# A change to a kernel

A Trainium2 kernel in raw Bass. Each change is traced through the code before it is run; then its result is given, and at the end why.

## The inputs

From the reference program:

~~~python
kernel_name = 'mk_perceiver_d1_seqx_r4_e1e522'
~~~

The reference program's inputs, by name, type and shape:

~~~text
x: float32 [64, 64, 256]
ctx_768: float32 [64, 256, 192]
L0_xattn_Wv: float32 [128, 256]
L0_xattn_bv: float32 [128]
L0_xattn_Wt: float32 [128, 192]
L0_xattn_bt: float32 [128]
L0_attn_wq: float32 [256, 256]
L0_attn_bq: float32 [256]
L0_attn_wk: float32 [256, 256]
L0_attn_bk: float32 [256]
L0_attn_wv: float32 [256, 256]
L0_attn_bv: float32 [256]
L0_attn_wo: float32 [256, 256]
L0_attn_bo: float32 [256]
L0_ffn_router_w: float32 [256, 14]
L0_ffn_w1: float32 [14, 256, 512]
L0_ffn_b1: float32 [14, 512]
L0_ffn_w2: float32 [14, 512, 256]
L0_ffn_b2: float32 [14, 256]
~~~

## The kernel

This version passes the check below. Parts that the changes do not touch are left out, as marked.

~~~python
from contextlib import ExitStack
import numpy as np
import concourse.bass as bass
from concourse import mybir
F32 = mybir.dt.float32
BF16 = mybir.dt.bfloat16
U32 = mybir.dt.uint32
I32 = mybir.dt.int32
ALU = mybir.AluOpType
ACT = mybir.ActivationFunctionType
AX = mybir.AxisListType
P = 128
B, S, D = 64, 64, 256
SC, DC, H = 256, 192, 128
NH, HD = 16, 16
E, F = 14, 512
NTOK = B * S
NT = NTOK // P
CB = DC - P
NB = NT // 2
CW = 4 * SC + 2 * SC
KC = D // P
FC = F // P
# ... lines 24 to 26 left out
HG = RG // HD
VW = 2 * (HD + 1)
W2N = 16
W2C = E * FC * D // W2N
NSLOT = NTOK // P + E - 1
# ... lines 32 to 37 left out
LN_EPS, ATT_EPS, COS_EPS = 1e-5, 1e-8, 1e-8
ZEROED, CONSTS = 8, 12
LO, HI = 8, 28
RING, RLO, RHI = 8, 12, 28
RESTS = 12
TURN = 4
GROUP = 4
DX = D + E
# ... lines 46 to 48 left out
LOG_SCALE = 2.0 ** -10
def need(engine, semaphore, value, most=None):
    if isinstance(value, int):
        if value <= 0:
            return
        if most is not None:
            value = min(value, most)
    engine.wait_ge(semaphore, value)
def run_steps(engine, step, first, last, lo=LO, hi=HI, turn=TURN):
    for i in range(first, lo):
        step(i, i % turn)
    with engine.Fori(0, (hi - lo) // turn) as n:
        for k in range(turn):
            step(n * turn + (lo + k), (lo + k) % turn)
    for i in range(hi, last):
        step(i, i % turn)
def live(t):
    return not isinstance(t, int) or 0 <= t < NT
def paired(t):
    return not isinstance(t, int) or 0 <= t < NB
def run_slots(engine, step, first, last, used_tab, begin=0):
    run_steps(engine, lambda i, k: step(i, k, (0, EVEN)), begin, EVEN + last, HEAD + 1, EVEN - 4)
# ... lines 71 to 73 left out
            step(i, i % 4, (EVEN, NSLOT))
def within(t, part):
    return not isinstance(t, int) or part[0] <= t < part[1]
def arrivals(t, slot, ring, each):
# ... lines 78 to 85 stand in the diff
            return ctx.enter_context(nc.sbuf_tensor(name, shape, dtype))
        def sem(name):
            return ctx.enter_context(nc.semaphore(name))
        w2_s = sb("w2_s", [P, E * FC * D])
        tok = sb("tok", [P, NT * D])
        ring = sb("ring", [P, 4, KC * F])
        w1_s = ring
# ... lines 93 to 103 stand in the diff
        av_s = sb("av_s", [P, KC, DX])
        wo_s = sb("wo_s", [P, KC, DX])
        woN_s = sb("woN_s", [P, KC, D])
        rt_s = sb("rt_s", [P, KC, E])
        boc_s = sb("boc_s", [P, KC])
        bor_s = sb("bor_s", [P, KC, E])
# ... lines 110 to 115 stand in the diff
        bo_s = sb("bo_s", [P, D])
        b1_s = sb("b1_s", [P, E * FC])
        ident = sb("ident", [P, P])
        ones = sb("ones", [P, P])
        ones16 = sb("ones16", [P, P], BF16)
        before16 = sb("before16", [P, P], BF16)
        mhalf = sb("mhalf", [P, 1])
        eps = sb("eps", [P, 1])
# ... lines 124 to 133 left out
        vT, vsq = (arena[:, 4096 + n * 2 * D:4096 + (n + 1) * 2 * D].rearrange("p (s j) -> p s j", s=2) for n in range(2))
        norm, rnorm, cos = (arena[:, 5120 + n * 4 * SC:5120 + (n + 1) * 4 * SC].rearrange("p (s j) -> p s j", s=2)
# ... lines 136 to 144 left out
        yout = arena[:, 3584:4608].rearrange("p (s j) -> p s j", s=4)
        slot_b2 = arena[:, 0:4 * D].rearrange("p (s j) -> p s j", s=4)
        slot_rec = sb("slot_rec", [P, 4, REC])
# ... lines 148 to 154 stand in the diff
        stats = sb("stats", [P, 2, 6])
        mv = sb("mv", [P, 2, 2, 2])
        mean = sb("mean", [P, NT])
# ... lines 158 to 186 left out
        earlier = sb("earlier", [P, E], BF16)
# ... lines 188 to 213 left out
        psum = ctx.enter_context(nc.psum_tensor("psum", [P, 8 * 512], F32))
        def bank(n, width=512):
            return psum[:, n * 512:n * 512 + width]
        fold = bank(1)[:, 400:400 + 4 * E].rearrange("p (n e) -> p n e", e=E)
        def t_bank(p, b):
# ... lines 219 to 224 stand in the diff
        rec_in = [sem(f"rec_in{n}") for n in range(4)]
        w1_in = [sem(f"w1_in{n}") for n in range(4)]
        b2_in = [sem(f"b2_in{n}") for n in range(4)]
        y_out = [sem(f"y_out{n}") for n in range(4)]
# ... lines 229 to 235 stand in the diff
            o_psum rsum_ok on_ok ov_ok dot_ok coef_ok along_ok of_ok oT_psum oT_ok wo_psum x3_ok
            bo_added stats3_raw stats3_ok vareps3_ok rstd3_ok std_ok l1_ok logit_ok
            csum_psum centre_ok bor_ok fold_psum fold_ok
# ... lines 239 to 243 left out
        s = {n: sem(n) for n in names}
        block = ctx.enter_context(nc.Block())
        @block.sync
        def _(sp):
            rest = [(wq_s[:, :, :], wqT), (wk_s[:, :, :], wkT), (av_s[:, :, 0:D], avT), (wo_s[:, :, 0:D], woT),
                    (rt_s[:, :, :], routerT), (bq_s[:, :], bq), (bk_s[:, :], bk), (b1_s[:, :], b1T),
                    (woN_s[:, :, :], woN), (boc_s[:, :], boc),
                    (bv_s[:, :], bv.broadcast_to([P, D])), (bo_s[:, :], bo.broadcast_to([P, D]))]
            def load_x(i, k):
# ... lines 253 to 258 stand in the diff
                        sp.dma_start(to, source).then_inc(s["consts_in"], 16)
# ... lines 260 to 272 stand in the diff
            sp.dma_start(routed.rearrange("(e r) c -> r e c", r=REGION)[0:P],
                         pad_rec[:, :].unsqueeze(1).broadcast_to([P, E + 1, REC])).then_inc(s["pads_out"], 16)
            sp.wait_ge(s["zeroed"], ZEROED)
            def attention_moves(i, k):
                p = k % 2
                if isinstance(i, int) and i == LO - 1:
                    sp.wait_ge(s["cos_sbuf"], NB)
                if live(i):
                    need(sp, s["s_psum"], i - 1)
                if not isinstance(i, int):
                    sp.dma_start(w2_s[:, bass.ds((i - LO) * W2C, W2C)],
                                 w2[bass.ds(i - LO, 1)].rearrange("o p j -> (o p) j")).then_inc(s["w2_in"], 16)
# ... lines 285 to 296 left out
            sp.wait_ge(s["head_ok"], 2)
            sp.wait_ge(s["pads_out"], 16)
            for r in range(RING):
                sp.wait_ge(rec_out[r], arrivals(HEADT - RING + r, r, RING, 16))
            sp.wait_ge(s["s_psum"], NT - 1)
            def load_slot(i, k, part):
                if isinstance(i, int) and i == HEAD:
                    sp.wait_ge(s["plan_ok"], 3)
                    for r in range(RING):
                        sp.wait_ge(rec_out[r], arrivals(NT - RING + r, r, RING, 16))
                e = sp.value_load(expert_tab[0:1, bass.ds(i, 1)], min_val=0, max_val=E - 1)
                at = sp.value_load(base_tab[0:1, bass.ds(i, 1)], min_val=0, max_val=E * REGION)
                def load_record():
                    need(sp, s["g_y"], i - 3)
                    need(sp, s["g_token"], i - 3)
                    sp.dma_start(slot_rec[:, k, :], routed[bass.ds(at, P), :]).then_inc(rec_in[k], 16)
                def load_w1():
                    need(sp, s["g_hT_psum"], i - 3)
                    sp.dma_start(w1_s[:, k, :], w1[bass.ds(e, 1)].rearrange("o p j -> (o p) j")).then_inc(w1_in[k], 16)
# ... lines 316 to 322 left out
                sp.dma_start(slot_b2[:, k, :], b2[bass.ds(e, 1), :].broadcast_to([P, D])).then_inc(b2_in[k], 16)
                if isinstance(i, int) and i == part[1] - 1:
                    for t in range(i - 3, i + 1):
                        sp.wait_ge(y_out[t % 4], arrivals(t, t % 4, 4, 16))
            run_slots(sp, load_slot, 0, 0, used_tab)
        @block.gpsimd
        def _(pool):
            for tile, value in ((ident, 0.0), (mhalf, -0.5), (eps, LN_EPS), (ones, 1.0)):
                pool.memset(tile[:], value).then_inc(s["first_made"], 1)
            pool.wait_ge(s["first_made"], 4)
            pool.affine_select(out=ident[:, :], in_=ident[:, :], compare_op=ALU.not_equal, fill=1.0, base=0,
                               pattern=[[-1, P]], channel_multiplier=1).then_inc(s["first_made"], 1)
# ... lines 335 to 353 left out
                    pool.wait_ge(s["zeroed"], ZEROED)
                    pool.iota(pad_rec[:, R_TOK:R_TOK + 1].bitcast(U32), [[0, 1]], base=NOWHERE, channel_multiplier=0)\
                        .then_inc(s["consts_made"], 1)
# ... lines 357 to 369 stand in the diff
                    need(pool, s["stats_ok"], b + 1)
                    pool.tensor_tensor(vareps[:, pair], mv[:, 1 - p, :, 1], eps[:, :].broadcast_to([P, 2]), ALU.add)\
                        .then_inc(s["vareps_ok"], 1)
                    pool.tensor_copy(mean[:, pair], mv[:, 1 - p, :, 0])
                    need(pool, s["vareps_ok"], b + 1)
                    pool.tensor_tensor(rstd[:, pair], vareps[:, pair], mhalf[:, :].broadcast_to([P, 2]), ALU.pow)\
                        .then_inc(s["rstd_ok"], 1)
                    need(pool, s["rstd_ok"], b + 1)
                    pool.tensor_tensor(std[:, pair], vareps[:, pair], rstd[:, pair], ALU.mult).then_inc(s["std_ok"], 1)
                if paired(j):
                    need(pool, s["cos_sbuf"], j + 1)
                    both = tok[:, bass.ds(j * 2 * D, 2 * D)]
                    pool.tensor_tensor(both, both, cos[:, q, :], ALU.add).then_inc(s["tok_sum"], 1)
                if isinstance(j, int) and -2 <= j < 6:
                    later_consts(j + 2)
            def attention_step(i, k):
# ... lines 386 to 402 left out
                if live(y):
                    need(pool, s["on_ok"], y + 1)
                    pool.tensor_tensor(ov[:, :], o_n[:, :], v_s[:, (k - 3) % 4, :], ALU.mult).then_inc(s["ov_ok"], 1)
# ... lines 406 to 421 left out
                if live(i):
                    need(pool, s["xn_ok"], i + 1)
                    pool.tensor_tensor(rows(i), rows(i), bo_s[:, :], ALU.add).then_inc(s["bo_added"], 1)
                for x in sent:
                    send(x, x % RING if isinstance(x, int) else (k - 9) % RING)
                if live(i):
                    need(pool, s["val_ok"], i + 1)
                    need(pool, s["vvsum_raw"], i)
                    pool.tensor_tensor(vv[:, :], v_s[:, k % 4, :], v_s[:, k % 4, :], ALU.mult).then_inc(s["vv_ok"], 1)
                return send
            run_steps(pool, context_step, -4, NB - 1, 6, 10)
            pool.wait_ge(s["consts_in"], 16 * RESTS)
# ... lines 434 to 439 left out
            def expert_step(i, k, part):
# ... lines 441 to 444 left out
                if within(t, part):
# ... lines 446 to 448 left out
                    pool.tensor_tensor(token_of[:, r, :], slot_rec[:, r, R_TOK:R_TOK + 1].bitcast(U32), zero_u[:, :],
                                       ALU.add).then_inc(s["g_token"], 1)
                if not within(i, part):
                    return
                if isinstance(i, int) and i == HEAD:
                    for n in range(HEAD - 3, HEAD):
                        pool.wait_ge(y_out[n % 4], arrivals(n, n % 4, 4, 16))
# ... lines 456 to 474 left out
        def _(dve):
            dve.wait_ge(s["first_made"], 5)
            def ones_of_values():
                dve.wait_ge(s["zeroed"], ZEROED)
                for q in range(2):
                    for b in range(2):
                        dve.memset(vd[0:S, q, b, :, HD:HD + 1], 1.0).then_inc(s["vd_ones"], 1)
# ... lines 482 to 499 stand in the diff
                    for h in range(2):
# ... lines 501 to 512 stand in the diff
                    for h in range(2):
# ... lines 514 to 544 stand in the diff
                    dve.wait_ge(s["fold_psum"], 1)
                    dve.tensor_copy(wo_s[:, :, D:DX], fold[:, 1:1 + KC, :]).then_inc(s["fold_ok"], 1)
                    dve.tensor_copy(lbias[:, :], fold[:, 3, :]).then_inc(s["fold_ok"], 1)
                    dve.wait_ge(s["fold_ok"], 2)
# ... lines 549 to 556 stand in the diff
                t, u, y, w, z = i + 1, i - 1, i - 3, i - 4, i - 5
                if "tile" not in parts:
                    u = y = w = NT
                r = (k - 4) % RING
# ... lines 561 to 565 left out
                done = slice(k % RING, k % RING + GROUP)
# ... lines 567 to 578 left out
                if live(w):
# ... lines 580 to 583 left out
                    dve.tensor_tensor(rec[:, r, 0:D], bank(6, D), rows(w), ALU.add).then_inc(s["x3_ok"], 1)
# ... lines 585 to 600 left out
                def normalise(t, p):
                    if isinstance(t, int):
                        need(dve, s["std_ok"], t // 2 + 1 if t < RLO else NB)
                    need(dve, s["xT_psum"], t - 1)
                    dve.tensor_scalar(xn[:, p, :], rows(t), mean[:, bass.ds(t, 1)], rstd[:, bass.ds(t, 1)],
                                      ALU.subtract, ALU.mult).then_inc(s["xn_ok"], 1)
# ... lines 607 to 630 left out
                if settle:
                    need(dve, s["ranked_ok"], of_last)
                    dve.tensor_reduce(rank[:, :], ranked[:, :, :], AX.X, ALU.add).then_inc(s["rank_ok"], GROUP)
# ... lines 634 to 637 left out
                if live(y):
                    need(dve, s["dot_ok"], y + 1)
                    need(dve, s["rvv_ok"], y + 1)
                    dve.tensor_tensor(coef[:, :], dot[:, :], rvv[:, (k - 3) % 4, :], ALU.mult).then_inc(s["coef_ok"], 1)
# ... lines 642 to 644 left out
                if settle:
                    need(dve, s["esum_ok"], of_last)
                    dve.tensor_tensor(earlier[:, :], earlier[:, :], esum[:, :], ALU.add).then_inc(s["earlier_ok"], GROUP)
# ... lines 648 to 661 left out
                if live(i):
                    need(dve, s["val_psum"], i + 1)
                    need(dve, s["along_ok"], i - 3)
                    dve.tensor_tensor(v_s[:, k % 4, :], bank(6, D), bv_s[:, :], ALU.add).then_inc(s["val_ok"], 1)
                if "finish" in aside:
                    aside["finish"]()
                if live(y):
                    need(dve, s["along_ok"], y + 1)
                    need(dve, s["oT_psum"], y - 1)
                    dve.tensor_tensor(o_f[:, (k - 3) % 2, :], o_n[:, :], along[:, :], ALU.subtract).then_inc(s["of_ok"], 1)
# ... lines 672 to 797 left out
            def normalise_slot(t, r):
                need(dve, rec_in[r], arrivals(t, r, 4, 16))
                need(dve, s["g_xT_psum"], t - 1)
                dve.tensor_scalar(xg[:, r % 2, :], slot_rec[:, r, 0:D], slot_rec[:, r, R_MEAN:R_MEAN + 1],
                                  slot_rec[:, r, R_RSTD:R_RSTD + 1], ALU.subtract, ALU.mult).then_inc(s["g_xg"], 1)
            def finish_slot(u, r):
# ... lines 804 to 806 left out
                dve.tensor_tensor(ysum[:, p, :], bank(2 + p, D), slot_b2[:, r, :], ALU.add).then_inc(s["g_ysum"], 1)
# ... lines 808 to 810 left out
                dve.scalar_tensor_tensor(yout[:, r, :], ysum[:, p, :], slot_rec[:, r, R_PROB:R_PROB + 1],
                                         slot_rec[:, r, 0:D], ALU.mult, ALU.add).then_inc(s["g_y"], 1)
# ... lines 813 to 852 left out
        @block.scalar
        def _(act):
            act.dma_start(wt_s[:, :, :], wtT).then_inc(s["wt_in"], 16)
# ... lines 856 to 880 stand in the diff
                    need(act, s["t_psum"], t + 1)
# ... lines 882 to 887 stand in the diff
                act.activation(probT[:, p, :], psum[:, 1024:2048], ACT.Copy).then_inc(s["pT_ok"], 1)
            def route_exponents(z):
                need(act, s["lcs_ok"], z + 1)
                need(act, s["lsum_ok"], z - 3)
                act.activation(expl[:, :, :], lcs[:, :, :], ACT.Exp).then_inc(s["expl_ok"], GROUP)
            def copy_output(y, q):
                need(act, s["oT_psum"], y + 1)
                need(act, s["wo_psum"], y - 1)
                act.activation(oT[:, q, :], bank(5, D), ACT.Copy).then_inc(s["oT_ok"], 1)
            def exponentiate(u, q):
                need(act, s["centred"], u + 1)
                act.activation(prob[:, q, :], prob[:, q, :], ACT.Exp, scale=HD ** -0.5).then_inc(s["exp_ok"], 1)
# ... lines 900 to 909 left out
            def attention_step(i, k):
# ... lines 911 to 940 left out
                if live(t):
                    need(act, s["xT_psum"], t + 1)
                    need(act, s["val_psum"], t - 1)
                    act.activation(xnT[:, 1 - p, :], bank(5, D), ACT.Copy).then_inc(s["xT_ok"], 1)
                if live(i):
                    spread_keys((4, 6)).then_inc(s["kd_ok"], 1)
                if live(u):
# ... lines 948 to 954 stand in the diff
            attention_step(0, 0)
            context_step(NB + 1, NB + 1)
            run_steps(act, attention_step, 1, NT, RLO)
            def copy_slot(t, q):
                need(act, s["g_xT_psum"], t + 1)
                need(act, s["g_hT_psum"], t - 1)
                act.activation(xgT[:, q, :], bank(4, D), ACT.Copy).then_inc(s["g_xT"], 1)
            def gelu_slot(i, p, e):
                need(act, s["g_hT_psum"], i + 1)
                need(act, s["g_y_psum"], i - 1)
                for f in range(FC):
                    last = act.activation(hidT[:, p, f * P:(f + 1) * P], bank(p)[:, f * P:(f + 1) * P], ACT.Gelu,
                                          bias=b1_s[:, bass.ds(e * FC + f, 1)])
# ... lines 968 to 1008 left out
            run_slots(act, expert_step, -1, 0, used_tab, LOOSE)
        @block.tensor
        def _(pe):
# ... lines 1012 to 1017 stand in the diff
                mm.then_inc(signal, 1)
            def context_step(i, k):
                t, p, n, u, q = i, k % 2, i + 1, i - 1, (k - 1) % 2
                if paired(t):
# ... lines 1022 to 1024 left out
                    else:
                        need(pe, ctx_in[k], arrivals(t, k, 4, 16))
                    need(pe, s["t_sbuf"], t - 1)
                    pe.matmul(t_bank(p, 0), wt_s[:, 0, :], ctx_in_sb[:, k, 0:2 * SC], start=True, stop=False)
                    if isinstance(i, int) and i == 0:
# ... lines 1030 to 1055 stand in the diff
                if paired(t):
                    for b in range(2):
                        r = slice(b * CB, (b + 1) * CB)
                        mm = pe.matmul(t_bank(p, b), wt_s[r, 1, :], ctx_in_sb[r, k, 4 * SC:CW], start=False, stop=True)
                    mm.then_inc(s["t_psum"], 1)
                if paired(u):
                    need(pe, s["t_sbuf"], u + 1)
                    need(pe, s["cos_sbuf"], u)
                    for b in range(2):
                        h = slice(b * S, (b + 1) * S)
                        pe.matmul(bank(2)[h, :], ones[:, h], tsq[:, q, b * 2 * SC:(b + 1) * 2 * SC], start=True, stop=True)
                    for j in range(2):
                        for b in range(2):
                            h = slice(b * S, (b + 1) * S)
# ... lines 1070 to 1094 stand in the diff
                for n in range(NPAIR):
                    mm = pe.transpose(psum[:, 1024 + n * P:1024 + (n + 1) * P], prob[:, p, n * P:(n + 1) * P],
                                      ident[:, :])
                mm.then_inc(s["pT_psum"], 1)
# ... lines 1099 to 1101 left out
            def rank_group(last):
# ... lines 1103 to 1109 left out
                for back in range(1, GROUP):
                    mm = pe.matmul(rank_ps[:, back:, :], ones16[:, :], onehot[:, 0:GROUP - back, :],
                                   start=False, stop=back == GROUP - 1)
                mm.then_inc(s["rank_psum"], GROUP)
# ... lines 1114 to 1116 left out
            def weigh_values(v, p):
# ... lines 1118 to 1120 left out
                for n in range(NPAIR):
                    for b in range(2):
                        h = slice(b * S, (b + 1) * S)
                        mm = pe.matmul(bank(7)[h, n * VW:(n + 1) * VW], probT[:, p, n * P + b * S:n * P + (b + 1) * S],
                                       vd[:, p, b, n, :], start=True, stop=True)
                mm.then_inc(s["o_psum"], 1)
            def project(y, q):
                need(pe, s["logit_ok"], y)
                need(pe, s["oT_ok"], y + 1)
                for d in range(KC):
                    mm = pe.matmul(bank(6, DX), oT[:, q, d * P:(d + 1) * P], wo_s[:, d, :], start=d == 0,
                                   stop=d == KC - 1)
                mm.then_inc(s["wo_psum"], 1)
            def attention_step(i, k):
                p, t, u, v, y, w = k % 2, i + 1, i - 1, i - 2, i - 3, i - 4
                def scores(c):
                    q = (k - 1) % 2
                    for b in range(2):
                        h = slice(b * S, (b + 1) * S)
                        for g in range(2):
                            r = slice(g * RG, (g + 1) * RG)
                            mm = pe.matmul(bank(g)[h, c * HG * S:(c + 1) * HG * S],
# ... lines 1143 to 1160 left out
                if live(i):
                    need(pe, s["xT_ok"], i + 1)
                    need(pe, s["q_ok"], i)
                    for m, weight in enumerate((wk_s, wq_s)):
                        for c in range(KC):
                            at = (m * KC + c) * P
                            for d in range(KC):
                                mm = pe.matmul(bank(4)[:, at:at + P], weight[:, d, c * P:(c + 1) * P],
                                               xnT[:, p, d * P:(d + 1) * P], start=d == 0, stop=d == KC - 1)
                    mm.then_inc(s["qk_psum"], 1)
# ... lines 1171 to 1173 left out
                if live(i):
                    need(pe, s["l1_ok"], i)
                    need(pe, s["logit_ok"], i - 3)
                    if isinstance(i, int) and i == 0:
                        pe.wait_ge(s["t_sbuf"], NB)
                    for d in range(KC):
                        mm = pe.matmul(bank(6, DX), xnT[:, p, d * P:(d + 1) * P], av_s[:, d, :], start=d == 0,
                                       stop=d == KC - 1)
                    mm.then_inc(s["val_psum"], 1)
# ... lines 1183 to 1208 left out
            pe.wait_ge(s["vnorm_sbuf"], NB)
            attention_step(1, 1)
            pe.wait_ge(s["cos_sbuf"], NB)
# ... lines 1212 to 1214 left out
            def first_layer(i, r):
# ... lines 1216 to 1219 left out
                for f in range(FC):
                    for c in range(KC):
                        mm = pe.matmul(bank(p)[:, f * P:(f + 1) * P], w1_s[:, r, c * F + f * P:c * F + (f + 1) * P],
                                       xgT[:, p, c * P:(c + 1) * P], start=c == 0, stop=c == KC - 1)
                mm.then_inc(s["g_hT_psum"], 1)
# ... lines 1225 to 1228 left out
            def second_layer(u, q, e):
                need(pe, s["g_hT"], u + 1)
                need(pe, s["g_ysum"], u - 1)
                for f in range(FC):
                    mm = pe.matmul(bank(2 + q, D), hidT[:, q, f * P:(f + 1) * P],
                                   w2_s[:, bass.ds(e * (FC * D) + f * D, D)], start=f == 0, stop=f == FC - 1)
                mm.then_inc(s["g_y_psum"], 1)
# ... lines 1236 to 1280 left out
            for n, column in enumerate((slot_e, slot_b)):
                mm = pe.transpose(bank(7)[0:1, n * P:n * P + NSLOT], column[:, :], ident[0:NSLOT, 0:NSLOT])
            mm.then_inc(s["rows_psum"], 1)
# ... lines 1284 to 1299 left out
def columns(a):
    return np.ascontiguousarray(a.reshape(-1, P).T)
def in_order(a):
    n = a.reshape(KC, 2, HG, HD, -1).transpose(1, 0, 2, 3, 4)
    return np.ascontiguousarray(n.reshape(a.shape))
def lay_out(x, ctx_768, L0_xattn_Wv, L0_xattn_bv, L0_xattn_Wt, L0_xattn_bt, L0_attn_wq, L0_attn_bq, L0_attn_wk,
            L0_attn_bk, L0_attn_wv, L0_attn_bv, L0_attn_wo, L0_attn_bo, L0_ffn_router_w, L0_ffn_w1, L0_ffn_b1,
            L0_ffn_w2, L0_ffn_b2):
    w1 = L0_ffn_w1.reshape(E, KC, P, F).transpose(0, 2, 1, 3).reshape(E, P, KC * F)
    w2 = L0_ffn_w2.reshape(E, FC, P, D).transpose(0, 2, 1, 3).reshape(E, P, FC * D)
    ctx = ctx_768.reshape(NB, 2, 2, SC, DC)
# ... lines 1311 to 1316 stand in the diff
        "wtT": np.stack([wt[:P], np.concatenate([wt[P:], wt[P:]])], axis=1),
        "xb": np.concatenate([columns(L0_xattn_bv), columns(L0_xattn_bt)], axis=1),
        "wqT": rows_first(L0_attn_wq.T, KC),
        "wkT": rows_first(L0_attn_wk.T, KC),
        "avT": rows_first(in_order(L0_attn_wv).T, KC),
        "woT": rows_first(in_order(L0_attn_wo.T), KC),
        "bq": columns(L0_attn_bq),
        "bk": columns(L0_attn_bk),
        "bv": in_order(L0_attn_bv).reshape(1, D),
        "bo": np.ascontiguousarray(L0_attn_bo.reshape(1, D)),
        "boc": columns(L0_attn_bo),
# ... lines 1328 to 1344 left out
~~~

## The check

Each version is built for the chip and then run in the instruction-level simulator with its race detector on. The run must end, and the outputs must be finite and agree with the reference within bounds. A version can fail by a data race, a semaphore race, a deadlock, NaN or inf, wrong values, a read of memory that it has not written, or a refusal by the build. The simulator fills memory that was never written with NaN and refuses most reads of bytes that still belong to an earlier tile.

## Change 1, to the kernel above

~~~diff
--- before.py
+++ after.py
@@ -78,8 +78,9 @@
     if isinstance(t, int):
         return each * (t // ring + 1)
     return (t - slot) * (each // ring) + each
-def build(nc, x, ctxT, wvT, wtT, xb, wqT, wkT, avT, woT, bq, bk, bv, bo, boc, woN, routerT, w1, w2, b1T, b2, out):
+def build(nc, x, xT, ctxT, wvT, wtT, xb, wqT, wkT, avT, woT, bq, bk, bv, bo, boc, woN, routerT, w1, w2, b1T, b2, out):
     routed = nc.dram_tensor("routed", ((E + 1) * REGION, REC), F32).ap()
+    deviations = nc.dram_tensor("deviations", (NB, P, 2), F32).ap()
     ctx = ExitStack()
     with ctx:
         def sb(name, shape, dtype=F32):
@@ -93,11 +94,12 @@
         ctx_in_sb = w2_s[:, 0:4 * CW].rearrange("p (s j) -> p s j", s=4)
         tT, tsq = (w2_s[:, 4 * CW + n * 8 * SC:4 * CW + (n + 1) * 8 * SC].rearrange("p (s j) -> p s j", s=2)
                    for n in range(2))
-        pair_xn, pair_xnT = (w2_s[:, 4 * CW + 16 * SC + n * 4 * D:4 * CW + 16 * SC + (n + 1) * 4 * D]
-                             .rearrange("p (s j) -> p s j", s=2) for n in range(2))
+        xT_s = w2_s[:, 4 * CW + 16 * SC:4 * CW + 16 * SC + 8 * D].rearrange("p (s j) -> p s j", s=4)
+        std_b = w2_s[:, 4 * CW + 16 * SC + 8 * D:4 * CW + 16 * SC + 10 * D].rearrange("p (s j) -> p s j", s=2)
         def rows(t):
             return tok[:, bass.ds(t * D, D)]
         wv_s = sb("wv_s", [P, KC, H])
+        wvc_s = sb("wvc_s", [P, KC, H])
         wt_s = sb("wt_s", [P, 2, H])
         wq_s = sb("wq_s", [P, KC, D])
         wk_s = sb("wk_s", [P, KC, D])
@@ -110,6 +112,7 @@
         lbias = sb("lbias", [P, E])
         xb_s = sb("xb_s", [P, 2])
         xbv_s, xbt_s = xb_s[:, 0:1], xb_s[:, 1:2]
+        xbs_s = sb("xbs_s", [P, 1])
         bq_s = sb("bq_s", [P, KC])
         bk_s = sb("bk_s", [P, KC])
         bv_s = sb("bv_s", [P, D])
@@ -148,7 +151,9 @@
         pair_stats = sb("pair_stats", [P, 2, 2, 6])
         pair_mv = sb("pair_mv", [P, 2, 2, 2])
         pair_vareps = sb("pair_vareps", [P, 2, 2])
-        pair_rstd = sb("pair_rstd", [P, 2, 2])
+        pair_rstd = sb("pair_rstd", [P, NT])
+        pair_rvar = sb("pair_rvar", [P, NT])
+        pair_std = sb("pair_std", [P, NT])
         vnorm = sb("vnorm", [P, 2, 2])
         xn = sb("xn", [P, 2, D])
         xnT = sb("xnT", [P, 2, D])
@@ -219,6 +224,8 @@
             return bank(4 + 2 * p + b)
         x_in = [sem(f"x_in{n}") for n in range(4)]
         ctx_in = [sem(f"ctx_in{n}") for n in range(4)]
+        xT_in = [sem(f"xT_in{n}") for n in range(4)]
+        std_in = [sem(f"std_in{n}") for n in range(2)]
         kd_in = [sem(f"kd_in{n}") for n in range(2)]
         swap_in = [sem(f"swap_in{n}") for n in range(2)]
         rec_out = [sem(f"rec_out{n}") for n in range(RING)]
@@ -229,7 +236,7 @@
         names = """
             first_made
             wv_in wt_in xb_in ctx_head_in consts_in zeroed consts_made vd_ones w2_in pads_out
-            a_stats_raw a_stats a_vareps a_rstd a_xn a_xT_psum a_xT t_psum t_sbuf v_psum v_sbuf
+            a_stats_raw a_stats a_vareps a_rstd a_std std_out t_psum t_sbuf v_psum v_sbuf vsq_ok
             vnorm_psum vnorm_sbuf dots_psum norms_kept norms_log norms_inv cos_sbuf tok_sum
             stats_raw stats_ok vareps_ok rstd_ok xn_ok xT_psum xT_ok qk_psum k_ok q_ok
             val_psum val_ok vv_ok vvsum_raw rvv_raw rvv_ok vd_ok kd_ok s_psum smax_ok centred exp_ok pT_psum pT_ok
@@ -253,6 +260,8 @@
                 need(sp, x_in[k], arrivals(i - 4, k, 4, 16))
                 sp.dma_start(tok[:, bass.ds(i * 2 * D, 2 * D)].rearrange("p (j d) -> p j d", j=2),
                              x[bass.ds(i * 2 * P, 2 * P), :].rearrange("(j p) d -> p j d", j=2)).then_inc(x_in[k], 16)
+            def load_xT(i, k):
+                sp.dma_start(xT_s[:, k], xT[bass.ds(i, 1)].rearrange("o p j -> (o p) j")).then_inc(xT_in[k], 16)
             def load_tokens(i, k):
                 if isinstance(i, int) and i == 6:
                     for to, source in rest:
@@ -260,13 +269,17 @@
                 if isinstance(i, int) and i == 0:
                     load_x(0, 0)
                     sp.dma_start(ctx_in_sb[:, 0, 0:2 * SC], ctxT[0, :, 0:2 * SC]).then_inc(s["ctx_head_in"], 16)
+                    load_xT(0, 0)
+                    sp.dma_start(ctx_in_sb[:, 0, 2 * SC:CW], ctxT[0, :, 2 * SC:CW]).then_inc(ctx_in[0], 16)
                     load_x(1, 1)
-                    sp.dma_start(ctx_in_sb[:, 0, 2 * SC:CW], ctxT[0, :, 2 * SC:CW]).then_inc(ctx_in[0], 16)
                 else:
                     need(sp, s["t_psum"], i - 3)
                     sp.dma_start(ctx_in_sb[:, k], ctxT[bass.ds(i, 1)].rearrange("o p j -> (o p) j"))\
                         .then_inc(ctx_in[k], 16)
-                if paired(i + 2):
+                    load_xT(i, k)
+                    if isinstance(i, int) and i < 4:
+                        load_x(i + 1, (k + 1) % 4)
+                if paired(i + 2) and not (isinstance(i, int) and i < 3):
                     load_x(i + 2, (k + 2) % 4)
             run_steps(sp, load_tokens, 0, NB, 8, 12)
             sp.wait_ge(s["consts_made"], CONSTS)
@@ -357,13 +370,18 @@
             def context_step(j, k):
                 n, p, q = j + 4, k % 2, k % 2
                 if paired(n):
+                    pair = bass.ds(n * 2, 2)
                     need(pool, s["a_stats"], n + 1)
-                    pool.tensor_tensor(pair_vareps[:, p], pair_mv[:, p, :, 1], eps[:, :].broadcast_to([P, 2]), ALU.add)\
+                    need(pool, s["a_std"], n - 1)
+                    pool.tensor_scalar(pair_vareps[:, p], pair_mv[:, p, :, 1], LN_EPS, 1.0 / LOG_SCALE, ALU.add, ALU.mult)\
                         .then_inc(s["a_vareps"], 1)
                     need(pool, s["a_vareps"], n + 1)
-                    need(pool, s["a_xn"], n - 1)
-                    pool.tensor_tensor(pair_rstd[:, p], pair_vareps[:, p], mhalf[:, :].broadcast_to([P, 2]), ALU.pow)\
+                    pool.tensor_tensor(pair_rstd[:, pair], pair_vareps[:, p], mhalf[:, :].broadcast_to([P, 2]), ALU.pow)\
                         .then_inc(s["a_rstd"], 1)
+                    need(pool, s["a_rstd"], n + 1)
+                    pool.tensor_tensor(pair_rvar[:, pair], pair_rstd[:, pair], pair_rstd[:, pair], ALU.mult)
+                    pool.tensor_tensor(pair_std[:, pair], pair_vareps[:, p], pair_rstd[:, pair], ALU.mult)\
+                        .then_inc(s["a_std"], 1)
                 b = j - 1
                 if paired(b):
                     pair = bass.ds(b * 2, 2)
@@ -482,18 +500,8 @@
                         dve.memset(vd[S:P, q, b, :, VW - 1:VW], 1.0).then_inc(s["vd_ones"], 1)
                 dve.memset(ends[:, :, :], 0.0).then_inc(s["vd_ones"], 1)
             def context_step(j, k):
-                v, t, n = j + 1, j + 3, j + 4
+                v, n = j + 1, j + 4
                 p, q = (k + 1) % 2, k % 2
-                def normalise():
-                    need(dve, s["a_rstd"], t + 1)
-                    need(dve, s["a_xT_psum"], t - 1)
-                    for h in range(2):
-                        made = dve.tensor_scalar(pair_xn[:, p, h * D:(h + 1) * D], rows(t * 2 + h), pair_mv[:, p, h, 0:1],
-                                                 pair_rstd[:, p, h:h + 1], ALU.subtract, ALU.mult)
-                    made.then_inc(s["a_xn"], 1)
-                opening = isinstance(j, int) and j < 0
-                if paired(t) and opening:
-                    normalise()
                 if paired(n):
                     need(dve, x_in[k], arrivals(n, k, 4, 16))
                     need(dve, s["a_vareps"], n - 1)
@@ -501,12 +509,13 @@
                         raw = dve.bn_stats(pair_stats[:, q, h], rows(n * 2 + h))
                     raw.then_inc(s["a_stats_raw"], 1)
                     need(dve, s["a_stats_raw"], n + 1)
-                if paired(t) and not opening:
-                    normalise()
-                if paired(n):
                     for h in range(2):
                         whole = dve.bn_aggr(pair_mv[:, q, h, :], pair_stats[:, q, h])
                     whole.then_inc(s["a_stats"], 1)
+                if isinstance(n, int) and n == 0:
+                    dve.wait_ge(s["csum_psum"], 1)
+                    dve.scalar_tensor_tensor(wvc_s[:, :, :], bank(0, H).unsqueeze(1).broadcast_to([P, KC, H]), -1.0 / D,
+                                             wv_s[:, :, :], ALU.mult, ALU.add).then_inc(s["centre_ok"], 1)
                 b = j - 1
                 if paired(b):
                     need(dve, s["tok_sum"], b + 1)
@@ -514,31 +523,41 @@
                         raw = dve.bn_stats(stats[:, h, :], rows(b * 2 + h))
                     raw.then_inc(s["stats_raw"], 1)
                 if paired(j):
+                    need(dve, s["vnorm_psum"], j + 1)
+                    need(dve, s["a_std"], j + 1)
+                    need(dve, s["norms_kept"], j - 1)
+                    dve.tensor_tensor(vnorm[:, q, :], bank(q)[:, 2 * P:2 * P + 2], pair_rvar[:, bass.ds(j * 2, 2)], ALU.mult)\
+                        .then_inc(s["vnorm_sbuf"], 1)
+                if paired(v):
+                    need(dve, s["v_psum"], v + 1)
+                    need(dve, s["dots_psum"], v - 1)
+                    need(dve, std_in[p], arrivals(v, p, 2, 16))
+                    if isinstance(v, int) and v == 0:
+                        dve.wait_ge(s["first_made"], 6)
+                    dve.scalar_tensor_tensor(vT[:, p, :].rearrange("f (h t) -> f h t", h=2),
+                                             std_b[:, p, :].rearrange("f (t h) -> f h t", h=2), xbs_s[:, :],
+                                             bank(p, 2 * P).rearrange("f (h t) -> f h t", h=2), ALU.mult, ALU.add)\
+                        .then_inc(s["v_sbuf"], 1)
+                if paired(j):
                     need(dve, s["dots_psum"], j + 1)
                     need(dve, s["norms_log"], j - 1)
                     need(dve, s["vnorm_sbuf"], j + 1)
                     for h in range(2):
                         kept = dve.tensor_scalar(norm[:, q, h * SC:(h + 1) * SC], bank(2)[:, h * SC:(h + 1) * SC],
-                                                 vnorm[:, q, h:h + 1], COS_EPS ** 2, ALU.mult, ALU.max)
+                                                 vnorm[:, q, h:h + 1], LOG_SCALE * COS_EPS ** 2, ALU.mult, ALU.max)
                     kept.then_inc(s["norms_kept"], 1)
-                if paired(v):
-                    need(dve, s["vnorm_psum"], v + 1)
+                if paired(b):
                     need(dve, s["stats_raw"], b + 1)
                     need(dve, s["std_ok"], b - 1)
-                    dve.tensor_copy(vnorm[:, p, :], bank(1)[:, 2 * P:2 * P + 2]).then_inc(s["vnorm_sbuf"], 1)
-                if paired(b):
-                    if isinstance(b, int):
-                        need(dve, s["stats_raw"], b + 1)
-                        need(dve, s["std_ok"], b - 1)
                     for h in range(2):
                         whole = dve.bn_aggr(mv[:, p, h, :], stats[:, h, :])
                     whole.then_inc(s["stats_ok"], 1)
                 if isinstance(v, int) and v == NB - 3:
                     dve.wait_ge(s["consts_in"], 16 * RESTS)
-                    dve.wait_ge(s["csum_psum"], 1)
+                    dve.wait_ge(s["csum_psum"], 2)
                     dve.scalar_tensor_tensor(av_s[:, :, D:DX], fold[:, 0:1, :].broadcast_to([P, KC, E]), -1.0 / D,
                                              rt_s[:, :, :], ALU.mult, ALU.add).then_inc(s["centre_ok"], 1)
-                    dve.wait_ge(s["centre_ok"], 1)
+                    dve.wait_ge(s["centre_ok"], 2)
                     dve.tensor_tensor(bor_s[:, :, :], av_s[:, :, D:DX],
                                       boc_s[:, :].unsqueeze(2).broadcast_to([P, KC, E]), ALU.mult).then_inc(s["bor_ok"], 1)
                 if isinstance(v, int) and v == NB - 2:
@@ -549,8 +568,11 @@
                 if paired(j):
                     need(dve, s["norms_inv"], j + 1)
                     need(dve, s["tok_sum"], j - 1)
-                    dve.scalar_tensor_tensor(cos[:, q, :], rnorm[:, q, :], LOG_SCALE ** 0.5, bank(3), ALU.mult, ALU.mult)\
-                        .then_inc(s["cos_sbuf"], 1)
+                    for h in range(2):
+                        c = slice(h * SC, (h + 1) * SC)
+                        made = dve.scalar_tensor_tensor(cos[:, q, c], rnorm[:, q, c], pair_rstd[:, bass.ds(j * 2 + h, 1)],
+                                                        bank(3)[:, c], ALU.mult, ALU.mult)
+                    made.then_inc(s["cos_sbuf"], 1)
                 if isinstance(j, int) and j == NB - 4:
                     ones_of_values()
             def attention_step(i, k, parts=("tile", "ranked", "lcs", "routes", "probs"), aside=()):
@@ -856,25 +878,23 @@
             act.dma_start(wv_s[:, :, :], wvT).then_inc(s["wv_in"], 16)
             act.dma_start(xb_s[:, :], xb).then_inc(s["xb_in"], 16)
             act.preload_act_table_set("natural_log_exp_and_others")
+            act.wait_ge(s["xb_in"], 16)
+            act.wait_ge(s["first_made"], 5)
+            act.activation(xbs_s[:, :], xbv_s, ACT.Copy, scale=LOG_SCALE ** 0.5).then_inc(s["first_made"], 1)
             def context_step(i, k):
-                t, p, n, q, w = i, k % 2, i + 1, (k + 1) % 2, i - 2
+                t, p, n, x, w = i, k % 2, i + 1, i + 2, i - 2
                 if paired(w):
                     need(act, s["norms_kept"], w + 1)
                     need(act, s["cos_sbuf"], w - 1)
-                    act.activation(rnorm[:, p, :], norm[:, p, :], ACT.Ln, scale=LOG_SCALE).then_inc(s["norms_log"], 1)
+                    act.activation(rnorm[:, p, :], norm[:, p, :], ACT.Ln).then_inc(s["norms_log"], 1)
                     need(act, s["norms_log"], w + 1)
                     act.activation(rnorm[:, p, :], rnorm[:, p, :], ACT.Exp, scale=-0.5).then_inc(s["norms_inv"], 1)
-                if paired(t):
-                    if isinstance(i, int) and i == 0:
-                        act.wait_ge(s["xb_in"], 16)
-                    need(act, s["v_psum"], t + 1)
-                    need(act, s["dots_psum"], t - 1)
-                    act.activation(vsq[:, p, :], bank(1, 2 * P), ACT.Square, bias=xbv_s)
-                    act.activation(vT[:, p, :], bank(1, 2 * P), ACT.Identity, bias=xbv_s).then_inc(s["v_sbuf"], 1)
-                if paired(n):
-                    need(act, s["a_xT_psum"], n + 1)
-                    need(act, s["v_psum"], n - 1)
-                    act.activation(pair_xnT[:, q, :], bank(0), ACT.Copy).then_inc(s["a_xT"], 1)
+                def square():
+                    need(act, s["v_sbuf"], t + 1)
+                    need(act, s["vnorm_psum"], t - 1)
+                    act.activation(vsq[:, p, :], vT[:, p, :], ACT.Square).then_inc(s["vsq_ok"], 1)
+                if paired(t) and not (isinstance(t, int) and t == 0):
+                    square()
                 if isinstance(n, int) and n == NB:
                     attention_step(-1, 3)
                 if paired(t):
@@ -882,6 +902,18 @@
                     both = psum[:, (4 + 2 * p) * 512:(6 + 2 * p) * 512]
                     act.activation(tT[:, p, :], both, ACT.Identity, bias=xbt_s)
                     act.activation(tsq[:, p, :], both, ACT.Square, bias=xbt_s).then_inc(s["t_sbuf"], 1)
+                if isinstance(t, int) and t == 0:
+                    square()
+                if paired(n):
+                    m = 1 - p
+                    need(act, s["std_out"], arrivals(n, 0, 1, 16))
+                    need(act, s["v_sbuf"], n - 1)
+                    act.dma_start(std_b[:, m, :], deviations[bass.ds(n, 1)].rearrange("o p h -> o (p h)").broadcast_to([P, 2 * P]))\
+                        .then_inc(std_in[m], 16)
+                if paired(x):
+                    need(act, s["a_std"], x + 1)
+                    act.dma_start(deviations[bass.ds(x, 1)].rearrange("o p h -> (o p) h"), pair_std[:, bass.ds(x * 2, 2)])\
+                        .then_inc(s["std_out"], 16)
             def copy_probabilities(v, p):
                 need(act, s["pT_psum"], v + 1)
                 need(act, s["o_psum"], v - 1)
@@ -948,7 +980,7 @@
                     exponentiate(u, (k - 1) % 2)
                 if live(u):
                     spread_values(u, (k - 1) % 2, (k - 1) % 4)
-            run_steps(act, context_step, -1, NB, 4, 12)
+            run_steps(act, context_step, -2, NB, 4, 12)
             context_step(NB, NB)
             act.wait_ge(s["consts_in"], 16 * RESTS)
             act.wait_ge(s["vd_ones"], 9)
@@ -1012,6 +1044,10 @@
             pe.wait_ge(s["first_made"], 5)
             for n in range(12):
                 pe.matmul(bank(7, P), ident[:, :], ones[:, :], start=True, stop=True)
+            pe.wait_ge(s["wv_in"], 16)
+            for c in range(KC):
+                mm = pe.matmul(bank(0, H), ones[:, :], wv_s[:, c, :], start=c == 0, stop=c == KC - 1)
+            mm.then_inc(s["csum_psum"], 1)
             def turn(tile, source, signal):
                 for c in range(KC):
                     mm = pe.transpose(tile[:, c * P:(c + 1) * P], source[:, c * P:(c + 1) * P], ident[:, :])
@@ -1030,26 +1066,24 @@
                         pe.wait_ge(ctx_in[0], 16)
                     pe.matmul(t_bank(p, 1), wt_s[:, 0, :], ctx_in_sb[:, k, 2 * SC:4 * SC], start=True, stop=False)
                     if isinstance(i, int) and i == 0:
-                        pe.wait_ge(s["wv_in"], 16)
-                    need(pe, s["a_xT"], t + 1)
-                    need(pe, s["vnorm_sbuf"], t)
-                    need(pe, s["v_sbuf"], t)
+                        pe.wait_ge(s["centre_ok"], 1)
+                    need(pe, xT_in[k], arrivals(t, k, 4, 16))
+                    need(pe, s["vnorm_sbuf"], t - 1)
+                    need(pe, s["v_sbuf"], t - 1)
                     if isinstance(t, int) and t == NB - 2:
                         pe.wait_ge(s["bor_ok"], 1)
                     if isinstance(t, int) and t == NB - 1:
                         pe.wait_ge(s["fold_ok"], 2)
                     for c in range(KC):
-                        mm = pe.matmul(bank(1, 2 * P), wv_s[:, c, :], pair_xnT[:, p, c * 2 * P:(c + 1) * 2 * P],
+                        mm = pe.matmul(bank(p, 2 * P), wvc_s[:, c, :], xT_s[:, k, c * 2 * P:(c + 1) * 2 * P],
                                        start=c == 0, stop=c == KC - 1)
                     mm.then_inc(s["v_psum"], 1)
-                if paired(n):
-                    need(pe, s["a_xn"], n + 1)
-                    need(pe, s["a_xT"], n)
-                    for c in range(KC):
-                        for h in range(2):
-                            mm = pe.transpose(bank(0)[:, (2 * c + h) * P:(2 * c + h + 1) * P],
-                                              pair_xn[:, q, h * D + c * P:h * D + (c + 1) * P], ident[:, :])
-                    mm.then_inc(s["a_xT_psum"], 1)
+                if paired(u):
+                    need(pe, s["vsq_ok"], u + 1)
+                    for j in range(2):
+                        mm = pe.matmul(bank(q)[:, 2 * P + j:2 * P + j + 1], vsq[:, q, j * P:(j + 1) * P], ones[:, 0:1],
+                                       start=True, stop=True)
+                    mm.then_inc(s["vnorm_psum"], 1)
                 if isinstance(n, int) and n == NB:
                     pe.wait_ge(s["t_sbuf"], NB - 1)
                     attention_step(-1, 3)
@@ -1070,25 +1104,21 @@
                             mm = pe.matmul(bank(3)[h, j * SC:(j + 1) * SC], vT[:, q, j * P + b * S:j * P + (b + 1) * S],
                                            tT[:, q, (2 * b + j) * SC:(2 * b + j + 1) * SC], start=True, stop=True)
                     mm.then_inc(s["dots_psum"], 1)
-                if paired(t):
-                    need(pe, s["v_sbuf"], t + 1)
-                    if isinstance(t, int) and t == NB - 3:
-                        pe.wait_ge(s["consts_in"], 16 * RESTS)
+                if isinstance(t, int) and t == NB - 3:
+                    pe.wait_ge(s["consts_in"], 16 * RESTS)
+                    pe.wait_ge(s["v_sbuf"], t + 1)
+                    for a in range(KC):
+                        mm = pe.matmul(fold[:, 0, :], ones[:, :], rt_s[:, a, :], start=a == 0, stop=a == KC - 1)
+                    mm.then_inc(s["csum_psum"], 1)
+                if isinstance(t, int) and t == NB - 2:
+                    pe.wait_ge(s["vnorm_sbuf"], t)
+                    for d in range(KC):
                         for a in range(KC):
-                            mm = pe.matmul(fold[:, 0, :], ones[:, :], rt_s[:, a, :], start=a == 0, stop=a == KC - 1)
-                        mm.then_inc(s["csum_psum"], 1)
-                    if isinstance(t, int) and t == NB - 2:
-                        for d in range(KC):
-                            for a in range(KC):
-                                pe.matmul(fold[:, 1 + d, :], woN_s[:, a, d * P:(d + 1) * P], av_s[:, a, D:DX], start=a == 0,
-                                          stop=a == KC - 1)
-                        for a in range(KC):
-                            mm = pe.matmul(fold[:, 3, :], ones[:, :], bor_s[:, a, :], start=a == 0, stop=a == KC - 1)
-                        mm.then_inc(s["fold_psum"], 1)
-                    for j in range(2):
-                        mm = pe.matmul(bank(1)[:, 2 * P + j:2 * P + j + 1], vsq[:, p, j * P:(j + 1) * P], ones[:, 0:1],
-                                       start=True, stop=True)
-                    mm.then_inc(s["vnorm_psum"], 1)
+                            pe.matmul(fold[:, 1 + d, :], woN_s[:, a, d * P:(d + 1) * P], av_s[:, a, D:DX], start=a == 0,
+                                      stop=a == KC - 1)
+                    for a in range(KC):
+                        mm = pe.matmul(fold[:, 3, :], ones[:, :], bor_s[:, a, :], start=a == 0, stop=a == KC - 1)
+                    mm.then_inc(s["fold_psum"], 1)
             def turn_probabilities(v, p):
                 need(pe, s["exp_ok"], v + 1)
                 need(pe, s["pT_ok"], v)
@@ -1311,6 +1341,7 @@
     wt = L0_xattn_Wt.T
     return {
         "x": np.ascontiguousarray(x.reshape(NTOK, D)),
+        "xT": np.ascontiguousarray(x.reshape(NB, 2 * P, KC, P).transpose(0, 3, 2, 1).reshape(NB, P, KC * 2 * P)),
         "ctxT": np.concatenate([ctx[..., :P].transpose(0, 4, 2, 1, 3).reshape(NB, P, 4 * SC),
                                 ctx[..., P:].transpose(0, 2, 4, 1, 3).reshape(NB, P, 2 * SC)], axis=2),
         "wvT": rows_first(L0_xattn_Wv.T, KC),
~~~

### Trace

1. The hunks in order.
   - Signature and DRAM: `xT` is added, and `deviations` (16,128,2).
   - Overlay of `w2_s`: `pair_xn`/`pair_xnT` go; `xT_s` (4 slots) and `std_b` (2 slots) come.
   - SBUF: `wvc_s`, `xbs_s`, and `pair_rstd`, `pair_rvar`, `pair_std` at [P, 32].
   - Semaphores: `xT_in`×4 and `std_in`×2; three names go and `a_std`, `std_out`, `vsq_ok` come.
   - SP: load order, `load_xT`.
   - Pool: scaled variance, rvar, std.
   - DVE: normalise removed, centred weight, `vnorm`, `vT`, new scales, `csum_psum`/`centre_ok` counts, two-part `cos`.
   - ACT: `xbs_s`, square, two DMAs per step, first step -2.
   - PE: column sum in bank 0, `v` in bank(p), vnorm moved to u, fold blocks.
   - Host: `xT` layout.

2. Overlay bytes. 4*CW = 6144, +16*SC = 10240, `xT_s` ends at 12288, `std_b` at 12800. `w2_s` has 14*4*256 = 14336 elements, so it fits. The `w2` loads come after `sp.wait_ge(s["cos_sbuf"], NB)`. By then DVE has read every `std_b` and PE every `xT_s`. New SBUF is about 1.4 KiB per partition; the total cannot be formed.

3. SP order. x loads: step 0 gives 0 and 1, step 1 gives 2, step 2 gives 3, step 3 gives 4 and then 5 (`i < 3` is false), step 4 gives 6. Each pair is loaded once, with slots i%4. Is an `xT_s` slot overwritten early? At i=4, `need(sp, s["t_psum"], i - 3)` asks for 1. That is signalled at the end of PE step 0, behind its v matmuls, and matmuls complete in program order per the Trainium skill's TensorE page. In the loop at i=8 it asks for 5, so tile 4 is done. Slot reuse is ordered.

4. Pool. At n=0: vareps, rstd after `a_rstd` 0 and `a_vareps` 1, then rvar and std after `a_rstd` 1. The vareps slot for n=2 waits `a_std` 1, so its readers have finished. rvar carries no increment, but each Q7 core does its share of rvar before std, and std completes only when all cores have signalled; `a_std` therefore covers rvar. The new pair_rstd columns are never reused. DVE rewriting `pair_mv` still waits `a_vareps` n-1.

5. Arithmetic. vareps' = 1024(var+eps); rstd' = rstd/32; std' = 32·std; `xbs_s` = bias/32. Hence vT = Wc·x + bias·std = std·v. vsq sums to std²|v|², times rvar' = rstd²/1024, giving |v|²/1024. norm = max(|v|²|t|², eps²)/1024, rnorm = 32/(|v||t|), times rstd/32, times std·v·t. That is the cosine, clamp included. `wvc_s`: ones·wv_s summed over both c gives the full column sum on every partition, times -1/256. This centres x correctly.

6. Layouts. `xT` is (NB, d, c, token), token = h*128+t, matching `c * 2 * P`. `deviations[n]` flattened is t*2+h, and DVE views `std_b` as "(t h) -> h t" against "(h t)". `pair_rstd[:, j*2+h]` is per token partition, the same as the rows of bank(3). The indices agree.

7. The DRAM trip. ACT i=-2 stores x=0 after `a_std` 1. i=-1 waits `std_out` 16, issues the read of 0 into std_b[0], then stores 1. i=6 waits 16*8, reads 7, stores 8. i=13 stores 15; i=14 waits 256 and reads 15. Each store is issued after all earlier ones have landed, so two stores never fill one count together, the hazard the Trainium skill's DMA page describes. `std_in[m]`: the read of n waits `v_sbuf` n-1, so tile n-2 has arrived and been consumed. DVE waits arrivals(v, p, 2, 16): v=0 gives 16, v=7 gives 64, which matches four odd reads. Ordered.

8. `first_made`: the printed Pool increments reach 5 and ACT adds the sixth only after waiting for 5. Could DVE's wait for 6 be met by another? Lines 335 to 353 are left out; no printed line adds one.

9. Banks 0 and 1. The column sum is in bank 0, read by DVE at j=-4 after `csum_psum` 1; PE writes v there only after `centre_ok` 1. For t=2, PE waits `vnorm_sbuf` 1 and `v_sbuf` 1, so DVE has finished tile 0 in bank 0. vnorm(u) is written after `vsq_ok` u+1, which follows `v_sbuf` u+1. It goes to columns 256 and 257, after v is read, so cleared bits do no harm. No same-bank overlap remains in the steady state.

10. Fold in bank 1. t=13 waits `v_sbuf` 14, and vnorm 11 was read (`vnorm_sbuf` 12). DVE reads it at j=12 after `csum_psum` 2. PE at t=14 waits `bor_ok` before vnorm(13) enters bank 1. The second fold waits `vnorm_sbuf` 14. t=15 waits `fold_ok` 2 before v in bank 1. After that vnorm(15) comes at PE step 16, and scores come after `pe.wait_ge(s["vnorm_sbuf"], NB)`.

11. Removed waits. ACT once waited `dots_psum` t-1 before overwriting tT. Is that lost? For t≥1 `square` first waits `v_sbuf` t+1, and DVE made that after `dots_psum` t-1. So tT and tsq remain ordered. vT itself: DVE at v waits `dots_psum` v-1, and its vnorm wait of `vnorm_psum` v implies ACT's squares through v-1. PE's dots get vT through `vsq_ok`. vsq reuse waits `vnorm_psum` t-1.

12. Cycles. Start: DVE j=-4 needs x 0 and the column sum; Pool gives `a_std` 1; ACT stores and reads; DVE j=-1 needs v_psum 1 and std_in 16; ACT step 0 converts t, then squares. PE step 1 needs only `xT_in[1]` before vnorm(0), and its later dots need t_sbuf 1. General v: DVE step v-1 needs PE step v up to its vnorm, which needs ACT square v-1, which needs DVE step v-2's v block. ACT's `a_std` v+2 at step v-1 needs DVE step v-3. All point backward. End: DVE j=13 writes vnorm before its `fold_psum` wait; PE's fold needs that and comes after dots 13. DVE j=15 now waits `vnorm_psum` 16, from the same PE step as the dots it awaited before. The interleaving in DVE's left-out tail is unseen.

13. Operands. `vT` and `vnorm` take one PSUM input each; `wvc_s` reads bank 0 and an SBUF tensor; the `cos` scalar is [P,1] in SBUF. Pool touches SBUF only. Plain DMAs on ACT have matching dtypes, and the broadcast is on the source. Six more semaphores.

14. Weighing. No fault was found. The riskiest new access is `std_b` rewritten by ACT's DMA while DVE may read it, closed by `need(act, s["v_sbuf"], n - 1)`; next is PE into the shared banks 0 and 1, closed by the `vnorm_sbuf` and `v_sbuf` waits. Residual risk lies in left-out lines and SBUF space. The forecast is a pass.

Verdict before the run: it passes the check (chance of passing: 83 in 100).

### Result

The version passed the check.

## Why change 1 passed

A near version failed with a data race:

~~~text
PsumBankConflict: PSUM bank conflict (core 0): DVE READ(psum) and the earlier PE WRITE(psum) both use PSUM bank 1, partitions 0-31, and nothing orders them: the earlier instruction is PE instruction #204 and engine DVE is only synchronized with PE instructions through #194.
Prior Instruction I-6885 :  PE Matmult out=[dt.float32@psum_set+912:[[4096, 128], [1, 14]]] in=[dt.float32@rt_s_set+14:[[28, 128], [1, 14]], dt.float32@ones_set:[[128, 128], [1, 128]]] start_tensor_calc=False stop_tensor_calc=True tile_size=(128, 128) tile_position=(0, 0)  update:S[csum_psum]++1
[cut]
~~~

From that version to this one:

~~~diff
--- before.py
+++ after.py
@@ -1107,8 +1107,10 @@
                 if isinstance(t, int) and t == NB - 3:
                     pe.wait_ge(s["consts_in"], 16 * RESTS)
+                    pe.wait_ge(s["v_sbuf"], t + 1)
                     for a in range(KC):
                         mm = pe.matmul(fold[:, 0, :], ones[:, :], rt_s[:, a, :], start=a == 0, stop=a == KC - 1)
                     mm.then_inc(s["csum_psum"], 1)
                 if isinstance(t, int) and t == NB - 2:
+                    pe.wait_ge(s["vnorm_sbuf"], t)
                     for d in range(KC):
                         for a in range(KC):
~~~

The easiest place to break is PSUM bank 1, shared by odd tiles' values, their vnorm columns and `fold`. At `t == NB - 3` (13), PE writes tile 13's values there, then the router sum, while DVE may still be reading the values for `vT`. `pe.wait_ge(s["v_sbuf"], t + 1)`, value 14, holds the sum until that read has completed.

The near version lacks this line. Its message names a PE write at `psum_set+912`, which is 512 + 400, the start of `fold`, with `update:S[csum_psum]++1`. The DVE instruction is not named. Counting PE matmuls back from #204 (2 fold, 4 dots, 2 `tsq` sums, 2 `t`) gives #194 as the last of vnorm(12). DVE awaits that just before its `vT` block, so the read is likely `vT` of tile 13.

The columns are disjoint, but the message counts banks. The Trainium skill's PSUM page states the same rule by bank and quadrant, with wrong data and an error on trn2.

`pe.wait_ge(s["vnorm_sbuf"], t)`, value 14, likewise orders DVE's read of vnorm(13) before the second fold. The fault of omitting it alone is not run.

The trace in hindsight. The forecast was right. Step 10 decided it: "t=13 waits `v_sbuf` 14" and "The second fold waits `vnorm_sbuf` 14" are the two lines that the near version lacks.

False, step 12: "PE step 1 needs only `xT_in[1]` before vnorm(0)". It also waits `ctx_in[1]` and `vsq_ok` 1; neither makes a cycle.

False, step 4: "rstd after `a_rstd` 0". The only wait between vareps and rstd is `a_vareps` 1; the `a_rstd` wait, value 1, stands after rstd.

Step 8 rested on left-out lines for the sixth `first_made`, step 12 for DVE's tail, and step 2 could not total SBUF. The pass settles these for the check only.

To carry over. When a value buffer moves into a PSUM bank that also holds a one-off matmul result, check for each such matmul that the other engine's last read of any column of that bank has been awaited.
